# A change to a kernel

A Trainium2 kernel in raw Bass. Each change is traced through the code before it is run; then its result is given, and at the end why.

## The kernel

This version passes the check below.

~~~python
from contextlib import ExitStack
import concourse.bass as bass
from concourse import mybir
F32 = mybir.dt.float32
I32 = mybir.dt.int32
ALU = mybir.AluOpType
ACT = mybir.ActivationFunctionType
P = 128
Q = 32
F = 27
D = 128
PACK = P // Q
HF = (F - 1) // 2
SLOTS = HF + 1
NC = (SLOTS + PACK - 1) // PACK
SPARE = Q - F
R = 125
MAXC = 10
SCALARS = (2, 5, 7)
HOT = 8
EARLY = (0, 0, 2, 2, 2, 1, 1, 2)
def bottom_places():
    places, first = [], 0
    used = SLOTS % PACK
    if used:
        places.append((0, Q * (PACK - used), Q * used, NC - 1))
        first = Q * (PACK - used)
    for k in range(SLOTS):
        count = min(SPARE, D - first)
        if count > 0:
            places.append((first, count, Q * (k % PACK) + F, k // PACK))
            first += count
    assert first == D
    return places
def build_tower(nc, bottom, ids, ids_hot, tables, gathered, hot, w_bottom, w_inter, b1, w2, b2, w3, ident_in, hot_row_in, mask_in, out):
    B = bottom.shape[0]
    T = B // P
    N1 = w_inter.shape[2]
    M1 = N1 // P
    N2 = w2.shape[2]
    M2 = N2 // P
    G = len(gathered)
    H = len(hot)
    GROUPS = [list(range(f, min(f + 4, G))) for f in range(0, G, 4)]
    NG = len(GROUPS)
    NROWS = 3
    NTAB = 4
    HALF = Q // 2
    chunks = [tables[f].shape[0] // R for f in hot]
    WT = max(chunks) * D
    before = [sum(chunks[:n]) for n in range(H + 1)]
    NOV, NOS = 6, 4
    NDIST = 2
    by_vector = [(n, c) for n in range(H) for c in range(chunks[n]) if c % 8 not in SCALARS]
    by_scalar = [(n, c) for n in range(H) for c in range(chunks[n]) if c % 8 in SCALARS]
    def chunk_number(made, j):
        n, c = made[j]
        return before[n] + c
    def made_before(made, n, c=0):
        return sum(m < (n, c) for m in made)
    F32R = mybir.dt.float32r
    with ExitStack() as ctx:
        def sb(name, shape, dt=F32):
            return ctx.enter_context(nc.sbuf_tensor(name, shape, dt))
        def ps(name, shape):
            return ctx.enter_context(nc.psum_tensor(name, shape, F32))
        def sem(name):
            return ctx.enter_context(nc.semaphore(name))
        ids_sb = sb("ids_sb", [P, T, F], I32)
        rows = sb("rows", [P, NROWS, G, D])
        xt = sb("xt", [D, T, P, F])
        bot = sb("bot", [P, T, D])
        bot_t = sb("bot_t", [D, T, P])
        ident = sb("ident", [P, P])
        wb = sb("wb", [P, 2, N1])
        wbs = sb("wbs", [P, N1])
        wi = sb("wi", [P, NC, N1])
        w2_sb = sb("w2_sb", [P, M1, N2])
        w3_sb = sb("w3_sb", [P, M2])
        b1_sb = sb("b1_sb", [P, M1])
        b2_sb = sb("b2_sb", [P, M2])
        z = sb("z", [P, NC, T, P])
        h1 = sb("h1", [P, 2, M1, P])
        h2 = sb("h2", [P, 2, M2, P])
        y_sb = sb("y_sb", [1, B])
        mask = sb("mask", [P, NC], I32)
        hot_row = sb("hot_row", [P, 2, 2, MAXC])
        ids_i = sb("ids_i", [H, B], I32)
        ids_r = sb("ids_r", [H, B], F32R)
        spread = sb("spread", [H, H, P], F32R)
        tab = sb("tab", [R, NTAB, WT])
        tab_hi = sb("tab_hi", [R, 3, WT], F32R)
        tab_lo = sb("tab_lo", [R, 3, WT], F32R)
        onehot_v = sb("onehot_v", [R, NOV, B], F32R)
        onehot_s = sb("onehot_s", [R, NOS, B], F32R)
        distance = sb("distance", [R, NDIST, B])
        NTP = 2
        HM = M1 // 2
        tp = [ps(f"tp{k}", [P, 4, P]) for k in range(NTP)]
        gram = ps("gram", [P, Q, Q])
        h1_bank = [ps(f"h1_bank{k}", [P, 512]) for k in range(2)]
        h1_ps = [h1_bank[k][:, 0:HM * P].rearrange("p (m b) -> p m b", m=HM) for k in range(2)]
        h2_ps = ps("h2_ps", [P, 512])
        y_ps = ps("y_ps", [P, 512])
        ids_ps_v = [h2_ps, y_ps]
        ids_ps_s = [gram[:, k * HALF:(k + 1) * HALF, :].rearrange("p q c -> p (q c)") for k in range(2)]
        hot_ps = h1_bank
        last_h2_ps = [h2_ps[:, 0:P], tp[0][:, 0, :]]
        ids_in = sem("ids_in")
        ident_in_s = sem("ident_in")
        bot_in = sem("bot_in")
        wb_in = sem("wb_in")
        wi_in = sem("wi_in")
        w2_in = sem("w2_in")
        small_in = sem("small_in")
        row_in = [[sem(f"row_in{t}_{g}") for g in range(NG)] for t in range(T)]
        ids_hot_in = sem("ids_hot_in")
        hot_row_in_s = sem("hot_row_in_s")
        mask_in_s = sem("mask_in_s")
        tab_in = [sem(f"tab_in{k}") for k in range(NTAB)]
        ids_cast = sem("ids_cast")
        ids_v_spread = sem("ids_v_spread")
        ids_s_spread = sem("ids_s_spread")
        hi_ready = sem("hi_ready")
        lo_ready = sem("lo_ready")
        onehot_v_ready = sem("onehot_v_ready")
        onehot_s_ready = sem("onehot_s_ready")
        distance_ready = sem("distance_ready")
        onehot_used = sem("onehot_used")
        hot_copied = sem("hot_copied")
        turned = sem("turned")
        tp_copied_v = sem("tp_copied_v")
        tp_copied_s = sem("tp_copied_s")
        wbs_ready = sem("wbs_ready")
        wbs_placed = sem("wbs_placed")
        bottom_placed = sem("bottom_placed")
        z_zeroed = sem("z_zeroed")
        gram_ready = sem("gram_ready")
        far_columns = sem("far_columns")
        packed = sem("packed")
        h1_done = sem("h1_done")
        h1_v_ready = sem("h1_v_ready")
        h1_s_ready = sem("h1_s_ready")
        h2_done = sem("h2_done")
        h2_ready = sem("h2_ready")
        y_done = sem("y_done")
        y_ready = sem("y_ready")
        last_h2_done = sem("last_h2_done")
        last_h2_ready = [sem(f"last_h2_ready{m}") for m in range(M2)]
        out_done = sem("out_done")
        def bank(t, g):
            return 1 + t * NG + g
        early_before = [sum(EARLY[:n]) for n in range(H + 1)]
        EARLY_BANKS = early_before[H]
        def early(n):
            return range(early_before[n], early_before[n + 1])
        def copied_by(n):
            return (tp_copied_v, n // 2 + 1) if n % 2 == 0 else (tp_copied_s, (n + 1) // 2)
        def evacuate(copy, eng, n):
            eng.wait_ge(turned, n + 1)
            if n == 0:
                return copy(bot_t[:, :, :], tp[0][:, 0:T, :])
            t, g = (n - 1) // NG, (n - 1) % NG
            fs = GROUPS[g]
            src = tp[n % NTP][:, 0:len(fs), :].rearrange("d f b -> d b f")
            return copy(xt[:, t, :, fs[0]:fs[-1] + 1], src)
        def pack_operands(t, s, g, first):
            n = len(range(g, SLOTS, PACK))
            src = gram[Q * s:Q * s + F, :, first + g:first + g + PACK * (n - 1) + 1:PACK].rearrange("i q c -> i c q")
            return z[Q * g:Q * g + F, 0:n, t, Q * s:Q * s + Q], src, n
        block = ctx.enter_context(nc.Block())
        @block.sync
        def _(sp):
            sp.dma_start(ids_sb[:, :, :], ids.rearrange("(t p) f -> p t f", p=P)).then_inc(ids_in, 16)
            def load_table(n):
                src = tables[hot[n]].rearrange("(p c) d -> p (c d)", c=chunks[n])
                for p0, p1 in ((0, R // 16 * 16), (R // 16 * 16, R)):
                    sp.dma_start(tab[p0:p1, n % NTAB, 0:chunks[n] * D], src[p0:p1, :]).then_inc(tab_in[n % NTAB], 16)
            sp.dma_start(ids_i[:, :], ids_hot).then_inc(ids_hot_in, 16)
            sp.dma_start(ident[:, :], ident_in).then_inc(ident_in_s, 16)
            load_table(0)
            sp.dma_start(hot_row[:, :, :, :], hot_row_in).then_inc(hot_row_in_s, 16)
            for n in range(1, min(NTAB, H)):
                load_table(n)
            sp.dma_start(bot[:, :, :], bottom.rearrange("(t p) d -> p t d", p=P)).then_inc(bot_in, 16)
            sp.dma_start(wb[:, :, :], w_bottom).then_inc(wb_in, 16)
            for n in range(NTAB, H):
                sp.wait_ge(hi_ready, n - NTAB + 1)
                sp.wait_ge(lo_ready, n - NTAB + 1)
                load_table(n)
            sp.dma_start(wi[:, :, :], w_inter).then_inc(wi_in, 16)
            sp.dma_start(mask[:, :], mask_in).then_inc(mask_in_s, 16)
            sp.wait_ge(z_zeroed, 1)
            sp.wait_ge(*copied_by(0))
            for row, count, p, c in bottom_places():
                sp.dma_start(z[p:p + count, c, :, :], bot_t[row:row + count, :, :]).then_inc(bottom_placed, 16)
            sp.wait_ge(wi_in, 16)
            sp.wait_ge(wbs_ready, 1)
            for row, count, p, c in bottom_places():
                sp.dma_start(wi[p:p + count, c, :], wbs[row:row + count, :]).then_inc(wbs_placed, 16)
            sp.dma_start(b1_sb[:, :], b1).then_inc(small_in, 16)
            sp.dma_start(b2_sb[:, :], b2).then_inc(small_in, 16)
            sp.dma_start(w3_sb[:, :], w3).then_inc(small_in, 16)
            sp.dma_start(w2_sb[:, :, :], w2).then_inc(w2_in, 16)
            sp.wait_ge(y_ready, T)
            sp.dma_start(out.rearrange("b o -> o b"), y_sb[:, :]).then_inc(out_done, 16)
            sp.wait_ge(out_done, 16)
        @block.gpsimd
        def _(pool):
            pool.wait_ge(ids_in, 16)
            for t in range(T):
                for g, fs in enumerate(GROUPS):
                    if t >= NROWS:
                        pool.wait_ge(turned, bank(t - NROWS, g) + 1)
                    for k in fs:
                        f = gathered[k]
                        pool.indirect_dma_start(
                            rows[:, t % NROWS, k, :], None, tables[f],
                            bass.IndirectOffsetOnAxis(ap=ids_sb[:, t, f:f + 1], axis=0),
                        ).then_inc(row_in[t][g], 16)
        @block.tensor
        def _(pe):
            def spread_ids(n):
                if n == 0:
                    pe.wait_ge(ids_cast, 2)
                if n >= 2:
                    pe.wait_ge(onehot_v_ready, made_before(by_vector, n - 1))
                    pe.wait_ge(onehot_s_ready, made_before(by_scalar, n - 1))
                pe.matmul(ids_ps_v[n % 2][0:R, :], spread[:, n, 0:R], ids_r[:, :], start=True,
                          stop=True).then_inc(ids_v_spread, 1)
                pe.matmul(ids_ps_s[n % 2][0:R, :], spread[:, n, 0:R], ids_r[:, :],
                          start=True,
                          stop=True).then_inc(ids_s_spread, 1)
            def turn_bank(n):
                if n >= NTP:
                    pe.wait_ge(*copied_by(n - NTP))
                if n == 0:
                    pe.wait_ge(ident_in_s, 16)
                    pe.wait_ge(bot_in, 16)
                    sources = [bot[:, t, :] for t in range(T)]
                else:
                    t, g = (n - 1) // NG, (n - 1) % NG
                    pe.wait_ge(row_in[t][g], 16 * len(GROUPS[g]))
                    sources = [rows[:, t % NROWS, f, :] for f in GROUPS[g]]
                for k, source in enumerate(sources):
                    last = pe.transpose(tp[n % NTP][:, k, :], source, ident[:, :])
                last.then_inc(turned, 1)
            for n in range(min(2, H)):
                spread_ids(n)
            for n in range(H):
                pe.wait_ge(hi_ready, n + 1)
                if n >= 2:
                    pe.wait_ge(hot_copied, n - 1)
                for c in range(chunks[n]):
                    if (n, c) in by_vector:
                        j = by_vector.index((n, c))
                        pe.wait_ge(onehot_v_ready, j + 1)
                        onehot = onehot_v[:, j % NOV, :]
                    else:
                        j = by_scalar.index((n, c))
                        pe.wait_ge(onehot_s_ready, j + 1)
                        onehot = onehot_s[:, j % NOS, :]
                    cols = slice(c * D, (c + 1) * D)
                    pe.matmul(hot_ps[n % 2][:, :], tab_hi[:, n % 3, cols], onehot, start=(c == 0), stop=False)
                    if c == 0:
                        pe.wait_ge(lo_ready, n + 1)
                    pe.matmul(hot_ps[n % 2][:, :], tab_lo[:, n % 3, cols], onehot,
                              start=False, stop=(c == chunks[n] - 1)).then_inc(onehot_used, 1)
                    for k, b in enumerate(early(n)):
                        if c == 2 + 3 * k:
                            turn_bank(b)
                if n + 2 < H:
                    spread_ids(n + 2)
            def turn(t, groups):
                for g in groups:
                    if bank(t, g) >= EARLY_BANKS:
                        turn_bank(bank(t, g))
            def grams(t):
                pe.wait_ge(*copied_by(bank(t, NG - 1)))
                pe.wait_ge(*copied_by(bank(t, NG - 2)))
                if t == 0:
                    pe.wait_ge(hot_copied, H)
                    pe.wait_ge(onehot_s_ready, len(by_scalar))
                if t >= 1:
                    pe.wait_ge(packed, PACK * t)
                for pair in (range(0, PACK // 2), range(PACK // 2, PACK)):
                    for q in range(Q):
                        for s in pair:
                            x = xt[:, t, Q * s + q, :]
                            last = pe.matmul(gram[Q * s:Q * s + F, q, 0:F], x, x, start=True, stop=True)
                    last.then_inc(gram_ready, 1)
            def layer1(t, m):
                if m == 0:
                    if t == 0:
                        pe.wait_ge(wbs_placed, 16 * len(bottom_places()))
                        pe.wait_ge(bottom_placed, 16 * len(bottom_places()))
                    pe.wait_ge(packed, PACK * (t + 1))
                if t >= 1 and m % HM == 0:
                    pe.wait_ge(h1_s_ready if m == 0 else h1_v_ready, t)
                psum, cols = h1_ps[m // HM][:, m % HM, :], slice(m * P, (m + 1) * P)
                for c in range(NC):
                    last = pe.matmul(psum, wi[:, c, cols], z[:, c, t, :], start=(c == 0), stop=(c == NC - 1))
                if m % HM == HM - 1:
                    last.then_inc(h1_done, 1)
            def layer2(t):
                if t == 0:
                    pe.wait_ge(w2_in, 16)
                pe.wait_ge(h1_s_ready, t + 1)
                pe.wait_ge(h1_v_ready, t + 1)
                if t == 0:
                    pe.wait_ge(onehot_v_ready, len(by_vector))
                if t >= 1:
                    pe.wait_ge(h2_ready, t)
                for m in range(M2):
                    for c in range(M1):
                        last = pe.matmul(h2_ps[:, m * P:(m + 1) * P], w2_sb[:, c, m * P:(m + 1) * P],
                                         h1[:, t % 2, c, :], start=(c == 0), stop=(c == M1 - 1))
                last.then_inc(h2_done, 1)
            def layer3(t):
                if t == 0:
                    pe.wait_ge(small_in, 48)
                pe.wait_ge(h2_ready, t + 1)
                if t >= 1:
                    pe.wait_ge(y_ready, t)
                for m in range(M2):
                    last = pe.matmul(y_ps[0:1, 0:P], w3_sb[:, m:m + 1], h2[:, t % 2, m, :],
                                     start=(m == 0), stop=(m == M2 - 1))
                last.then_inc(y_done, 1)
            for t in range(T):
                turn(t, [0, 1])
                if t >= 1:
                    layer1(t - 1, 0)
                turn(t, [2])
                if t >= 1:
                    layer1(t - 1, 1)
                turn(t, [3])
                if t >= 1:
                    for m in range(HM, M1):
                        layer1(t - 1, m)
                if t >= 2:
                    layer3(t - 2)
                turn(t, range(4, NG))
                grams(t)
                if t >= 1:
                    layer2(t - 1)
            layer3(T - 2)
            t = T - 1
            for m in range(M1):
                layer1(t, m)
            pe.wait_ge(h2_ready, t)
            for c in range(M1):
                if c % HM == 0:
                    pe.wait_ge(h1_s_ready if c == 0 else h1_v_ready, T)
                for m in range(M2):
                    last = pe.matmul(last_h2_ps[m], w2_sb[:, c, m * P:(m + 1) * P], h1[:, t % 2, c, :],
                                     start=(c == 0), stop=(c == M1 - 1))
                    if c == M1 - 1:
                        last.then_inc(last_h2_done, 1)
            pe.wait_ge(y_ready, t)
            for m in range(M2):
                pe.wait_ge(last_h2_ready[m], 1)
                last = pe.matmul(y_ps[0:1, 0:P], w3_sb[:, m:m + 1], h2[:, t % 2, m, :],
                                 start=(m == 0), stop=(m == M2 - 1))
            last.then_inc(y_done, 1)
        @block.vector
        def _(dve):
            dve.wait_ge(ids_hot_in, 16)
            dve.tensor_copy(ids_r[:, :], ids_i[:, :]).then_inc(ids_cast, 1)
            dve.memset(z[0:Q * (SLOTS % PACK), NC - 1, :, :], 0.0).then_inc(z_zeroed, 1)
            def split_low(n):
                dve.wait_ge(hi_ready, n + 1)
                if n >= 3:
                    dve.wait_ge(onehot_used, before[n - 2])
                w = chunks[n] * D
                dve.tensor_tensor(tab_lo[:, n % 3, 0:w], tab[:, n % NTAB, 0:w], tab_hi[:, n % 3, 0:w].bitcast(F32),
                                  ALU.subtract).then_inc(lo_ready, 1)
            def move_banks(banks):
                for n in banks:
                    if n % 2 == 0:
                        evacuate(dve.tensor_copy, dve, n).then_inc(tp_copied_v, 1)
            dve.wait_ge(hot_row_in_s, 16)
            for n in range(H):
                dve.wait_ge(ids_v_spread, n + 1)
                for c in range(chunks[n]):
                    if n == 0 and c == 1:
                        split_low(0)
                    if n + 1 < H and c == chunks[n] // 2:
                        split_low(n + 1)
                    if (n, c) not in by_vector:
                        continue
                    j = by_vector.index((n, c))
                    if j >= NOV:
                        dve.wait_ge(onehot_used, chunk_number(by_vector, j - NOV) + 1)
                    dve.tensor_scalar(onehot_v[:, j % NOV, :], ids_ps_v[n % 2][0:R, :],
                                      hot_row[0:R, 0, int(chunks[n] != MAXC), c:c + 1], None,
                                      ALU.is_equal).then_inc(onehot_v_ready, 1)
                move_banks(early(n))
                if n == H - 3:
                    dve.wait_ge(wb_in, 16)
                    dve.tensor_tensor(wbs[:, :], wb[:, 0, :], wb[:, 1, :], ALU.add).then_inc(wbs_ready, 1)
            def move(t, groups):
                move_banks([bank(t, g) for g in groups if bank(t, g) >= EARLY_BANKS])
            def near_columns(t):
                if t == 0:
                    dve.wait_ge(mask_in_s, 16)
                for s in range(PACK):
                    dve.wait_ge(far_columns, PACK * t + s + 1)
                    for g in range(PACK):
                        cells, columns, n = pack_operands(t, s, g, 0)
                        where = mask[Q * g:Q * g + F, 0:n].unsqueeze(2).broadcast_to([F, n, Q])
                        last = dve.copy_predicated(cells, where, columns)
                    last.then_inc(packed, 1)
            def hidden1(t):
                if t == 0:
                    dve.wait_ge(small_in, 48)
                dve.wait_ge(h1_done, 2 * t + 2)
                if t >= 2:
                    dve.wait_ge(h2_done, t - 1)
                for k in range(HM):
                    last = dve.tensor_scalar(h1[:, t % 2, HM + k, :], h1_ps[1][:, k, :], b1_sb[:, HM + k:HM + k + 1],
                                             0.0, ALU.add, ALU.max)
                last.then_inc(h1_v_ready, 1)
            def hidden2(t):
                dve.wait_ge(h2_done, t + 1)
                if t >= 2:
                    dve.wait_ge(y_done, t - 1)
                for m in range(M2):
                    last = dve.tensor_scalar(h2[:, t % 2, m, :], h2_ps[:, m * P:(m + 1) * P],
                                             b2_sb[:, m:m + 1], 0.0, ALU.add, ALU.max)
                last.then_inc(h2_ready, 1)
            def output(t):
                dve.wait_ge(y_done, t + 1)
                dve.tensor_copy(y_sb[0:1, t * P:(t + 1) * P], y_ps[0:1, 0:P]).then_inc(y_ready, 1)
            for t in range(T):
                move(t, [0, 1, 2, 3])
                if t >= 1:
                    hidden1(t - 1)
                if t >= 2:
                    output(t - 2)
                move(t, range(4, NG))
                near_columns(t)
                if t >= 1:
                    hidden2(t - 1)
            output(T - 2)
            hidden1(T - 1)
            dve.wait_ge(last_h2_done, 2)
            dve.wait_ge(y_done, T - 2)
            dve.tensor_scalar(h2[:, (T - 1) % 2, 1, :], last_h2_ps[1], b2_sb[:, 1:2], 0.0,
                              ALU.add, ALU.max).then_inc(last_h2_ready[1], 1)
            output(T - 1)
        @block.scalar
        def _(act):
            def split_high(n):
                act.wait_ge(tab_in[n % NTAB], 32 * (n // NTAB + 1))
                if n >= 3:
                    act.wait_ge(onehot_used, before[n - 2])
                w = chunks[n] * D
                act.copy(tab_hi[:, n % 3, 0:w], tab[:, n % NTAB, 0:w]).then_inc(hi_ready, 1)
            act.wait_ge(ident_in_s, 16)
            act.copy(spread[:, :, :], ident[0:H, 0:H].unsqueeze(2).broadcast_to([H, H, P])).then_inc(ids_cast, 1)
            def onehots(n):
                if n == 0:
                    act.wait_ge(hot_row_in_s, 16)
                act.wait_ge(ids_s_spread, n + 1)
                of_table = range(made_before(by_scalar, n), made_before(by_scalar, n + 1))
                for some in [of_table[k:k + 2] for k in range(0, len(of_table), 2)]:
                    for j in some:
                        c = by_scalar[j][1]
                        if j >= NDIST:
                            act.wait_ge(onehot_s_ready, j - NDIST + 1)
                        act.activation(distance[:, j % NDIST, :], ids_ps_s[n % 2][0:R, :], ACT.Abs,
                                       bias=hot_row[0:R, 1, int(chunks[n] != MAXC), c:c + 1]).then_inc(distance_ready, 1)
                    for j in some:
                        act.wait_ge(distance_ready, j + 1)
                        if j >= NOS:
                            act.wait_ge(onehot_used, chunk_number(by_scalar, j - NOS) + 1)
                        act.activation(onehot_s[:, j % NOS, :], distance[:, j % NDIST, :], ACT.Relu,
                                       bias=1.0, scale=-1.0).then_inc(onehot_s_ready, 1)
            def move_banks(banks):
                for n in banks:
                    if n % 2 == 1:
                        evacuate(act.copy, act, n).then_inc(tp_copied_s, 1)
            for n in range(min(2, H)):
                split_high(n)
            onehots(0)
            for n in range(H):
                if n + 1 < H:
                    onehots(n + 1)
                if n + 2 < H:
                    split_high(n + 2)
                move_banks(early(n))
                act.wait_ge(onehot_used, before[n + 1])
                act.copy(xt[:, :, :, G + n], hot_ps[n % 2][:, :].rearrange("d (t b) -> d t b", t=T)).then_inc(hot_copied, 1)
            def move(t, groups):
                move_banks([bank(t, g) for g in groups if bank(t, g) >= EARLY_BANKS])
            def all_far_columns(t):
                if t == 0:
                    act.wait_ge(z_zeroed, 1)
                for s in range(PACK):
                    act.wait_ge(gram_ready, 2 * t + s // (PACK // 2) + 1)
                    for g in range(PACK):
                        cells, columns, _ = pack_operands(t, s, g, HF)
                        last = act.copy(cells, columns)
                    last.then_inc(far_columns, 1)
            def hidden1(t):
                if t == 0:
                    act.wait_ge(small_in, 48)
                act.wait_ge(h1_done, 2 * t + 1)
                if t >= 2:
                    act.wait_ge(h2_done, t - 1)
                for k in range(HM):
                    last = act.activation(h1[:, t % 2, k, :], h1_ps[0][:, k, :], ACT.Relu, bias=b1_sb[:, k:k + 1])
                last.then_inc(h1_s_ready, 1)
            for t in range(T):
                move(t, [0, 1, 2])
                if t >= 1:
                    hidden1(t - 1)
                move(t, range(3, NG))
                all_far_columns(t)
            hidden1(T - 1)
            act.wait_ge(last_h2_done, 1)
            act.wait_ge(y_done, T - 2)
            act.activation(h2[:, (T - 1) % 2, 0, :], last_h2_ps[0], ACT.Relu,
                           bias=b2_sb[:, 0:1]).then_inc(last_h2_ready[0], 1)
def kernel(**inputs):
    import numpy as np
    import concourse.bacc as bacc
    from concourse.bass_utils import run_bass_kernel_spmd
    nc = bacc.Bacc("TRN2", target_bir_lowering=False, num_devices=1)
    w1 = np.asarray(inputs["W_top1"])
    n1 = w1.shape[1]
    tables = [np.asarray(inputs[f"tbl_{f}"]) for f in range(F)]
    hot = sorted(sorted(range(F), key=lambda f: (tables[f].shape[0], f))[:HOT])
    gathered = [f for f in range(F) if f not in hot]
    order = gathered + hot
    w_inter = np.zeros((P, NC, n1), w1.dtype)
    mask = np.zeros((P, NC), np.int32)
    for k in range(SLOTS):
        for r in range(F):
            far = k <= r < k + HF
            mask[Q * (k % PACK) + r, k // PACK] = not far
            if far or (k < SLOTS - 1 and r != k + HF):
                i, j = order[r], order[k + HF if far else k]
                i, j = max(i, j), min(i, j)
                w_inter[Q * (k % PACK) + r, k // PACK] = w1[D + i * (i - 1) // 2 + j]
    c, p = np.arange(MAXC), np.arange(P)[:, None]
    hot_row = np.stack([p * MAXC + c, p * 8 + c], axis=1)
    hot_row = np.stack([hot_row, -hot_row], axis=1).astype(np.float32)
    w_bottom = np.ascontiguousarray(np.stack([w1[:D], w1[-D:]], axis=1))
    def columns(a):
        a = np.asarray(a)
        return np.ascontiguousarray(a.reshape((a.shape[0] // P, P) + a.shape[1:]).swapaxes(0, 1))
    arrays = {
        "bottom": np.asarray(inputs["r_bottom_mlp_out"]), "ids": np.asarray(inputs["ids"]),
        "w_bottom": w_bottom, "w_inter": w_inter, "b1": columns(inputs["b_top1"]),
        "w2": columns(inputs["W_top2"]), "b2": columns(inputs["b_top2"]),
        "w3": columns(np.asarray(inputs["W_top3"])[:, 0]), "ident": np.eye(P, dtype=np.float32),
    }
    arrays["ids_hot"] = np.ascontiguousarray(arrays["ids"].T[hot])
    arrays["hot_row"] = hot_row
    arrays["mask"] = mask
    for f in range(F):
        arrays[f"tbl_{f}"] = tables[f]
    ap = {k: nc.dram_tensor(k + "_dram", a.shape, mybir.dt.from_np(a.dtype), kind="ExternalInput").ap() for k, a in arrays.items()}
    out = nc.dram_tensor("y_dram", (arrays["bottom"].shape[0], 1), F32, kind="ExternalOutput").ap()
    build_tower(nc, ap["bottom"], ap["ids"], ap["ids_hot"], [ap[f"tbl_{f}"] for f in range(F)], gathered, hot,
                ap["w_bottom"], ap["w_inter"],
                ap["b1"], ap["w2"], ap["b2"], ap["w3"], ap["ident"], ap["hot_row"], ap["mask"], out)
    r = run_bass_kernel_spmd(nc, [{k + "_dram": a for k, a in arrays.items()}], core_ids=[0])
    return r.results[0]["y_dram"]
~~~

## The check

Each version is built for the chip and then run in the instruction-level simulator with its race detector on. The run must end, and the outputs must be finite and agree with the reference within bounds. A version can fail by a data race, a semaphore race, a deadlock, NaN or inf, wrong values, a read of memory that it has not written, or a refusal by the build. The simulator fills memory that was never written with NaN and refuses most reads of bytes that still belong to an earlier tile.

## Change 1, to the kernel above

~~~diff
--- before.py
+++ after.py
@@ -150,6 +150,9 @@
         out_done = sem("out_done")
         def bank(t, g):
             return 1 + t * NG + g
+        AHEAD = [{}, {1: bank(2, 0), 3: bank(2, 1), 7: bank(2, 2)}, {1: bank(3, 0), 5: bank(3, 1)},
+                 {1: bank(3, 2), 5: bank(3, 3)}]
+        AHEAD_BANKS = [n for banks in AHEAD for n in banks.values()]
         early_before = [sum(EARLY[:n]) for n in range(H + 1)]
         EARLY_BANKS = early_before[H]
         def early(n):
@@ -273,7 +276,7 @@
                     spread_ids(n + 2)
             def turn(t, groups):
                 for g in groups:
-                    if bank(t, g) >= EARLY_BANKS:
+                    if bank(t, g) >= EARLY_BANKS and bank(t, g) not in AHEAD_BANKS:
                         turn_bank(bank(t, g))
             def grams(t):
                 pe.wait_ge(*copied_by(bank(t, NG - 1)))
@@ -281,9 +284,9 @@
                 if t == 0:
                     pe.wait_ge(hot_copied, H)
                     pe.wait_ge(onehot_s_ready, len(by_scalar))
-                if t >= 1:
-                    pe.wait_ge(packed, PACK * t)
                 for pair in (range(0, PACK // 2), range(PACK // 2, PACK)):
+                    if t >= 1:
+                        pe.wait_ge(packed, PACK * (t - 1) + pair[-1] + 1)
                     for q in range(Q):
                         for s in pair:
                             x = xt[:, t, Q * s + q, :]
@@ -326,23 +329,23 @@
                     last = pe.matmul(y_ps[0:1, 0:P], w3_sb[:, m:m + 1], h2[:, t % 2, m, :],
                                      start=(m == 0), stop=(m == M2 - 1))
                 last.then_inc(y_done, 1)
-            for t in range(T):
-                turn(t, [0, 1])
-                if t >= 1:
-                    layer1(t - 1, 0)
-                turn(t, [2])
-                if t >= 1:
-                    layer1(t - 1, 1)
-                turn(t, [3])
-                if t >= 1:
-                    for m in range(HM, M1):
-                        layer1(t - 1, m)
+            turn(0, range(NG))
+            turn(1, range(NG))
+            grams(0)
+            for t in range(1, T):
+                if t < T - 1:
+                    grams(t)
+                for m in range(M1):
+                    layer1(t - 1, m)
+                    if m in AHEAD[t]:
+                        turn_bank(AHEAD[t][m])
+                layer2(t - 1)
                 if t >= 2:
                     layer3(t - 2)
-                turn(t, range(4, NG))
-                grams(t)
-                if t >= 1:
-                    layer2(t - 1)
+                if t + 1 < T - 1:
+                    turn(t + 1, range(NG))
+            turn(T - 1, range(NG))
+            grams(T - 1)
             layer3(T - 2)
             t = T - 1
             for m in range(M1):
@@ -399,7 +402,8 @@
                     dve.wait_ge(wb_in, 16)
                     dve.tensor_tensor(wbs[:, :], wb[:, 0, :], wb[:, 1, :], ALU.add).then_inc(wbs_ready, 1)
             def move(t, groups):
-                move_banks([bank(t, g) for g in groups if bank(t, g) >= EARLY_BANKS])
+                move_banks([bank(t, g) for g in groups
+                            if bank(t, g) >= EARLY_BANKS and bank(t, g) not in AHEAD_BANKS])
             def near_columns(t):
                 if t == 0:
                     dve.wait_ge(mask_in_s, 16)
@@ -431,16 +435,21 @@
             def output(t):
                 dve.wait_ge(y_done, t + 1)
                 dve.tensor_copy(y_sb[0:1, t * P:(t + 1) * P], y_ps[0:1, 0:P]).then_inc(y_ready, 1)
-            for t in range(T):
-                move(t, [0, 1, 2, 3])
-                if t >= 1:
-                    hidden1(t - 1)
+            move(0, range(NG))
+            move(1, range(NG))
+            near_columns(0)
+            for t in range(1, T):
+                if t < T - 1:
+                    near_columns(t)
+                move_banks(AHEAD[t].values())
+                hidden1(t - 1)
+                hidden2(t - 1)
                 if t >= 2:
                     output(t - 2)
-                move(t, range(4, NG))
-                near_columns(t)
-                if t >= 1:
-                    hidden2(t - 1)
+                if t + 1 < T - 1:
+                    move(t + 1, range(NG))
+            move(T - 1, range(NG))
+            near_columns(T - 1)
             output(T - 2)
             hidden1(T - 1)
             dve.wait_ge(last_h2_done, 2)
@@ -492,7 +501,8 @@
                 act.wait_ge(onehot_used, before[n + 1])
                 act.copy(xt[:, :, :, G + n], hot_ps[n % 2][:, :].rearrange("d (t b) -> d t b", t=T)).then_inc(hot_copied, 1)
             def move(t, groups):
-                move_banks([bank(t, g) for g in groups if bank(t, g) >= EARLY_BANKS])
+                move_banks([bank(t, g) for g in groups
+                            if bank(t, g) >= EARLY_BANKS and bank(t, g) not in AHEAD_BANKS])
             def all_far_columns(t):
                 if t == 0:
                     act.wait_ge(z_zeroed, 1)
@@ -511,12 +521,19 @@
                 for k in range(HM):
                     last = act.activation(h1[:, t % 2, k, :], h1_ps[0][:, k, :], ACT.Relu, bias=b1_sb[:, k:k + 1])
                 last.then_inc(h1_s_ready, 1)
-            for t in range(T):
-                move(t, [0, 1, 2])
-                if t >= 1:
-                    hidden1(t - 1)
-                move(t, range(3, NG))
-                all_far_columns(t)
+            move(0, range(NG))
+            move(1, range(NG))
+            all_far_columns(0)
+            for t in range(1, T):
+                if t < T - 1:
+                    all_far_columns(t)
+                move_banks(n for m, n in AHEAD[t].items() if m < HM)
+                hidden1(t - 1)
+                move_banks(n for m, n in AHEAD[t].items() if m >= HM)
+                if t + 1 < T - 1:
+                    move(t + 1, range(NG))
+            move(T - 1, range(NG))
+            all_far_columns(T - 1)
             hidden1(T - 1)
             act.wait_ge(last_h2_done, 1)
             act.wait_ge(y_done, T - 2)
~~~

### Trace

1. Hunks, in order.
 - New `AHEAD` and `AHEAD_BANKS`: tables keyed by layer-1 index `m`, naming banks that are turned inside layer 1.
 - PE `turn` skips `AHEAD_BANKS`.
 - `grams` moves its `packed` wait into the pair loop, with a smaller count for the first pair (`gram`, two PSUM banks).
 - The PE main loop is reordered: grams(t) comes before layer1(t-1), and `turn_bank(AHEAD[t][m])` is issued from the `m` loop (`tp`, `turned`).
 - DVE `move` skips `AHEAD_BANKS`; its main loop is reordered and gains `move_banks(AHEAD[t].values())`.
 - ACT `move` gets the same skip; its loop is reordered, with AHEAD banks split at `m < HM`.

2. Sizes. G = 27 - 8 = 19, so NG = 5 (groups of 4,4,4,4,3). `ids_ps_v[..][0:R, :]` is 512 wide and receives `ids_r[:, :]` of width B, so B = 512 and T = 4. bank(t,g) = 1+5t+g: t=0 has 1..5, t=1 has 6..10, t=2 has 11..15, t=3 has 16..20. EARLY sums to 10, so banks 0..9 are early. AHEAD[1] = {1:11, 3:12, 7:13}, AHEAD[2] = {1:16, 5:17}, AHEAD[3] = {1:18, 5:19}.

3. What is M1? The keys 5 and 7 need M1 = 8. The removed loop ran `layer1(t - 1, 0)`, `layer1(t - 1, 1)`, then `for m in range(HM, M1)`. For t-1 < T-1 that computes every m only when HM = 2. With HM = 4, m = 2 and 3 would never be computed, and `last.then_inc(h1_done, 1)` at `m % HM == HM - 1` (m = 3) would never fire, so hidden1(0) on ACT would be fed only by m = 7. The passing code therefore requires HM = 2. M1 = 5 would give `h1_ps[m // HM]` index 2 in a two-entry list, so M1 = 4. The slice `h1_bank[k][:, 0:HM * P]`, 256 of 512 columns, agrees.

4. Which AHEAD banks does PE issue? `for m in range(M1)` gives m = 0..3. At t=1, m=1 turns 11 and m=3 turns 12; m=7 never comes, so 13 is not turned. At t=2 only 16 is turned, and at t=3 only 18. `turn(2, range(NG))` skips 13 through `not in AHEAD_BANKS`. Banks 13, 17 and 19 are never transposed by any printed line. The copy engines do not depend on m in that way: ACT runs `move_banks(n for m, n in AHEAD[t].items() if m >= HM)`, which includes 13.

5. Does the prologue reach that point? PE does turn(1), which is bank 10, waiting on copied_by(8) = (v,5) from the early copies; turned becomes 11. DVE copies 10 (turned ≥ 11), v = 6. grams(0) waits on copied_by(5) and copied_by(4), hot_copied 8 and the scalar one-hots, all produced earlier. gram_ready = 2 lets ACT run far(0) and DVE near(0), packed = 4. grams(1) waits on copied_by(10), copied_by(9), packed ≥ 2, then packed ≥ 4: met.

6. Is the split `packed` wait safe? The first pair writes partitions 0..63 of `gram`. packed ≥ 4(t-1)+2 means DVE finished s=0,1, and near(s) itself waited for far(s). Remaining readers are in quadrants 2 and 3. The Trainium skill's PSUM page says different quadrants of one bank may be accessed together. Each `start=True` clears bits only in the quadrants it writes. This closes.

7. Does far(1) now overlap layer1(0) on `z`? Far writes index t=1 and layer1 reads `z[:, c, 0, :]`, so the elements are disjoint. `xt` is likewise indexed by t, and nothing there is reused.

8. t=1 continued. layer1(0,0) waits on both placement semaphores, which SP raises without help from later PE work, and packed ≥ 4. After m=1, h1_done = 1 and bank 11 is turned (copied_by(9) = (s,5)), turned = 12. After m=3, h1_done = 2 and bank 12 is turned (copied_by(10) = (v,6)), turned = 13. ACT copies 11, s = 6, then does hidden1(0). DVE copies 12 (turned ≥ 13), v = 7, then does hidden1(0). layer2(0) has h1_s_ready and h1_v_ready at 1; h2_done = 1; DVE hidden2(0) runs.

9. turn(2) emits banks 14 and 15. turn_bank(14) waits on copied_by(12) = (v,7), met; it writes tp[0], turned = 14. ACT is at bank 13: `eng.wait_ge(turned, n + 1)` needs 14, which the increment for bank 14 meets. ACT therefore copies stale tp[1] (bank 11's data) into bank 13's columns and raises s to 7. That read is initialised and ordered: the last tp[1] write was bank 11, and the next PE write waits for this copy.

10. turn_bank(15) waits on copied_by(13) = (s,7), met by that copy; it writes tp[1], turned = 15. DVE copies bank 14 with turned ≥ 15, v = 8. ACT in move(2) reaches bank 15 and needs turned ≥ 16, but turned is 15.

11. Who raises turned to 16? PE continues into t=2 with `grams(2)`, whose first line is `pe.wait_ge(*copied_by(bank(t, NG - 1)))` = (tp_copied_s, 8). s is 7 and ACT makes it 8 only by copying bank 15. The next PE turn, bank 16, lies after grams(2) and layer1(1,1). So PE waits for ACT and ACT waits for PE. DVE stands in near(2) at far_columns ≥ 9, which ACT has not produced. SP waits for y_ready ≥ 4. No other engine increments `turned`. The cycle holds on every schedule.

12. Could something be reported before the stop? tp[0] is not rewritten after bank 14, and tp[1] is rewritten only behind s = 7. h1 banks: layer1(1) is never issued. y_ps is not yet touched by layer3. Pool waits `turned` at most bank(0,4)+1 = 6, so its row loads finish. `turned` is raised by PE alone, in program order, so no competing increments meet a wait. New operands are the old ones at new places, so no legality question arises. The wrong xt columns of step 9 never reach an output.

13. Weighing: the wrong copy for bank 13 is real, but the run cannot end, because `turned` stays at 15 while ACT needs 16 and PE needs tp_copied_s at 8. The forecast is a deadlock at grams(2), caused by AHEAD key 7 lying outside range(M1) with M1 = 4.

Verdict before the run: it deadlocks (chance of passing: 4 in 100).

### Result

The version deadlocked.

~~~text
DeadlockException: Deadlock detected!
simulate(): machine quiescent with 29 timeline(s) still parked — deadlock:
  core 0 I-121: parked on SemWait { wait: SyncWait { sync_type: semaphore, id: 160, ant_name: Some("y_ready"), wait_mode: sem_ge_imm, wait_value: Some(4), wait_reg: None }, receive_overhead_ns: 0 }
  core 0 I-1559: parked on SemWait { wait: SyncWait { sync_type: semaphore, id: 152, ant_name: Some("far_columns"), wait_mode: sem_ge_imm, wait_value: Some(9), wait_reg: None }, receive_overhead_ns: 7 }
  core 0 I-1857: parked on SemWait { wait: SyncWait { sync_type: semaphore, id: 144, ant_name: Some("turned"), wait_mode: sem_ge_imm, wait_value: Some(16), wait_reg: None }, receive_overhead_ns: 8 }
[cut]
~~~

## Trying a fix

Steps 3, 4 and 11 found this fault: `turned` 16 is ACT at bank 15, `far_columns` 9 is DVE, `y_ready` 4 is SP; PE's line is cut. A repair can place every AHEAD bank below `M1` = 4, in rising order; then all three rows change.

~~~diff
--- before.py
+++ after.py
@@ -151,6 +151,6 @@
         def bank(t, g):
             return 1 + t * NG + g
-        AHEAD = [{}, {1: bank(2, 0), 3: bank(2, 1), 7: bank(2, 2)}, {1: bank(3, 0), 5: bank(3, 1)},
-                 {1: bank(3, 2), 5: bank(3, 3)}]
+        AHEAD = [{}, {0: bank(2, 0), 1: bank(2, 1), 3: bank(2, 2)}, {0: bank(3, 0), 2: bank(3, 1)},
+                 {0: bank(3, 2), 2: bank(3, 3)}]
         AHEAD_BANKS = [n for banks in AHEAD for n in banks.values()]
         early_before = [sum(EARLY[:n]) for n in range(H + 1)]
~~~

PE now turns banks 10 to 20 in rising order, so each `turned` count names its bank, and bank 15 raises it to 16. ACT copies 11 before its `hidden1(0)`, and 13, 17 and 19 after the matching ones, as the split at `HM` = 2 asks. The main risk is a fault in the reordered tail that the deadlock hid; its waits on `packed`, `h2_ready`, `y_ready` and `copied_by(20)` all close when followed, so a pass is likely. Chance of passing: 92 in 100.

The patched version passed the check.

The run confirms that the patched version ends, with outputs inside the bounds and no race reported; it was not run on a chip. The patch cures the fault: PE turns banks 13, 17 and 19 as well. It gives up nothing of the change. The move of key 1 down to 0, made in all three rows, was not tested alone. That PE's wait is among the lines not shown is a likely guess.

## Why change 1 failed

The rule comes from the code: a wait ends only if a reachable increment meets it, and the count `turned` ≥ n + 1 names bank n only when PE turns every bank in ascending order. Before the change, PE and the copy engines picked banks by the same `EARLY_BANKS` test. The Trainium skill's page on hangs lists unsatisfiable waits as a cause, so a chip would hang too (not run).

The trace in hindsight. Steps 3 and 4 decided it: M1 = 4 was recovered from the removed loop, then compared with the keys. Steps 9 to 11 followed the counts to the stop, and these steps hold.

M1 and B are not printed; both were derived from printed lines, and the results agree with them. The second fault of step 9, ACT copying stale `tp[1]` data for bank 13, is absent from the patched version, because bank 13 is turned at m = 3, before bank 14. The split `packed` wait of step 6 and the order of `grams(1)` before `layer1(0, m)` from step 7 remain in the patched version, which passes the check; for the chip that settles nothing.

To carry over. When a table keyed by loop index decides which work one engine issues while other engines walk the table's values, check that every key lies inside the loop's range and that the values keep the order which the counting semaphore assumes.
